# A change to a kernel

A Trainium2 kernel in raw Bass. Each change is traced through the code before it is run; then its result is given, and at the end why.

## The inputs

From the reference program:

~~~python
kernel_name = 'mk_gnn_preln_d4_gnn_r8_c592e9'
~~~

The reference program's inputs, by name, type and shape:

~~~text
x: float32 [2500, 256]
src: int32 [80000]
dst: int32 [80000]
edge_attr_256: float32 [80000, 256]
edge_type_8: int32 [80000]
L0_gnn_W_l: float32 [256, 256]
L0_gnn_W_r: float32 [256, 256]
L0_gnn_b_r: float32 [256]
L1_gnn_W1: float32 [256, 512]
L1_gnn_b1: float32 [512]
L1_gnn_bn_gamma: float32 [512]
L1_gnn_bn_beta: float32 [512]
L1_gnn_W2: float32 [512, 256]
L1_gnn_b2: float32 [256]
L1_gnn_ln_w: float32 [256]
L1_gnn_ln_b: float32 [256]
L1_gnn_gn_w: float32 [256]
L1_gnn_gn_b: float32 [256]
L1_gnn_gn_ms: float32 [256]
L2_gnn_weight: float32 [8, 256, 256]
L2_gnn_bias: float32 [256]
L3_gnn_W: float32 [256, 256]
L3_gnn_a_src: float32 [8, 32]
L3_gnn_a_dst: float32 [8, 32]
L3_gnn_gamma: float32 [256]
L3_gnn_beta: float32 [256]
~~~

## The kernel

This version passes the check below. Parts that the changes do not touch are left out, as marked.

~~~python
from contextlib import ExitStack
import concourse.bass as bass
from concourse import mybir
F32 = mybir.dt.float32
I32 = mybir.dt.int32
F16 = mybir.dt.float16
ALU = mybir.AluOpType
ACT = mybir.ActivationFunctionType
AX = mybir.AxisListType
def gnn_kernel(nc, a, out):
    N, D = a["x"].shape
    E = a["src"].shape[0]
    NW, WN = 20, 125
    GT, TE = 5, 128
    GE = GT * TE
    NG = E // GE
    RING = 5
    CHUNK = 5
    NCH = NG // CHUNK
    WF = WN + 2
    assert NW * WN == N and NG * GE == E and NG % RING == 0 and NG <= 128
    R = a["L2_gnn_weight"].shape[0]
    H, HD = a["L3_gnn_a_src"].shape
    DH = D + H
    CH = CHUNK * H
# ... lines 26 to 29 left out
    BIG = 1e30
# ... lines 31 to 33 left out
    with ExitStack() as ctx:
        def sb(name, shape, dt=F32):
            return ctx.enter_context(nc.sbuf_tensor(name, shape, dt))
        def sem(name):
# ... lines 38 to 47 stand in the diff
        h = sb("h", [WN, NW, D])
        acc = sb("acc", [WN, NW, DH])
        stats = sb("stats", [WN, NW, 6])
# ... lines 51 to 53 left out
        stage = sb("stage", [128, 2 * CHUNK * GT * DH])
        rows_att = stage[:].rearrange("p (r j c) -> p r j c", r=2 * CHUNK, j=GT)
        rows = stage[:, 0:RING * GT * DH].rearrange("p (r j c) -> p r j c", r=RING, j=GT)
        attr = stage[:, RING * GT * DH:RING * GT * (DH + D)].rearrange("p (r j c) -> p r j c", r=RING, j=GT)
        src_idx = sb("src_idx", [128, NG + 2 * CHUNK, GT], I32)
# ... lines 59 to 65 stand in the diff
        ones = sb("ones", [128, 128])
        hT = sb("hT", [128, KD, N])
        scratch = hT[:].rearrange("p k n -> p (k n)")
        onehot_t = scratch[0:WN, 0:GE]
        penalty = scratch[0:WN, GE:2 * GE]
# ... lines 71 to 75 left out
        pieces = stage[0:NG, 0:2 * DH].rearrange("p (t c) -> p t c", t=2)
        piece_sel = stage[0:NG, CHUNK * GT * DH:CHUNK * GT * DH + 2 * N].rearrange("p (t n) -> p t n", t=2)
        dst_k = sb("dst_k", [128, NG, GT])
# ... lines 79 to 82 left out
        s_dst_wide = sb("s_dst_wide", [WN, 2, 2 * CH - H])
        s_src_c = sb("s_src_c", [128, GT, CHUNK, H])
        neg_node = sb("neg_node", [WN, NW])
        piece_max = sb("piece_max", [CH, NCH, 2])
        edges_row = sb("edges_row", [H, NG, 3])
# ... lines 88 to 94 stand in the diff
        z1T = stage[:, 0:KH * N].rearrange("p (k n) -> p k n", k=KH)
        nodes_b = sb("nodes_b", [WN, 2, 2 * D])
        nodesT_b = sb("nodesT_b", [128, 2, 4 * WN])
        onehot = [sb("onehot", [128, GT, WF])[:],
# ... lines 99 to 107 left out
        split = w12[0:WF, 0:CHUNK * DH].rearrange("p (b c) -> p b c", b=CHUNK)
# ... lines 109 to 125 left out
        psum = ctx.enter_context(nc.psum_tensor("psum", [128, 8 * 512], F32))
        bank = [psum[:, 512 * i:512 * i + 512] for i in range(8)]
# ... lines 128 to 134 stand in the diff
        starts_g = stage[0:NG, 7 * GE:8 * GE + 1]
        span_f = sb("span_f", [NG, 6])
        bounds = sb("bounds", [128, NW + RING + 1])
        cmp = sb("cmp", [NG, 2, NW - 1])
        rank = sb("rank", [NG, 7])
        src_g, rel_g, pos_g, win_g, above, inside, order = (scratch[0:NG, GE * k:GE * k + GE] for k in range(7))
# ... lines 141 to 145 left out
        before = sb("before", [128, 128])
# ... lines 147 to 154 left out
        level, run, top = (moves_flat[0:CH, GE * k:GE * k + GE] for k in range(3))
# ... lines 156 to 159 left out
        s_flt, s_lists_t, s_lists = sem("lists_float"), sem("lists_transposed"), sem("lists_ready")
# ... lines 161 to 170 left out
        s_rows = [[sem(f"rows_gathered{l}_{b}") for b in range(RING)] for l in range(3)]
# ... lines 172 to 176 left out
        MM_BASE, EV_BASE = [0, NW, NW, NW + R // 2 * NW], [0, NW, 2 * NW, 2 * NW + R // 2 * NW]
        s_nb, s_nt, s_ntc, s_mm, s_ev = (sem(n) for n in
# ... lines 179 to 182 left out
        s_seen = sem("exponents_seen")
# ... lines 184 to 186 left out
        s_drow, s_pen3 = [sem(f"dst_row_loaded{b}") for b in range(CHUNK)], sem("penalties_loaded")
        s_sel, s_sdst, s_pre, s_lrelu, s_argc, s_expc, s_wt, s_wc, s_msgc = (
            sem(n) for n in ("node_sel_ready", "s_dst_spread", "scores_summed", "scores_leaky", "chunk_exponents", "chunk_exp",
                             "weights_turned", "weights_in_rows", "rows_weighted"))
        s_first, s_more, s_split, s_part = sem("group_summed_first"), sem("window_summed_more"), sem("pieces_split"), [sem(f"piece_written{b}") for b in range(CHUNK)]
        s_max_t, s_max_r, s_piece, s_arg2, s_exp2, s_w2, s_scaled, s_join, s_joined = (
# ... lines 193 to 199 left out
        s_pen, s_pent = sem("starts_ready"), sem("start_table_written")
# ... lines 201 to 206 left out
        def pairs(eng, step):
            for b in range(2):
                step(0, b, True)
            with eng.Fori(1, NW // 2) as i:
                for b in range(2):
                    step(i, b, False)
        def rings(eng, step):
# ... lines 214 to 225 stand in the diff
            first_visit(first)
            with eng.If(eng.snap(end - first) > 1):
                second = nc.s_assert_within(eng.snap(first + 1), 1, NW - 1, skip_runtime_bounds_check_because=why)
                with eng.Fori(second, end) as w:
                    further_visit(w)
        def each_window(eng, g, first_visit, further_visit, by=0):
            visits_of(eng, window_word(eng, g, by), first_visit, further_visit)
        def chunks(eng, step):
            with eng.Fori(0, NCH // 2) as i:
                for p in range(2):
                    step(2 * i + p, i, p, False)
            step(NCH - 1, NCH // 2, 0, True)
        def by_order(eng, when_unsorted, when_sorted):
            eng.wait_ge(s_order, 1)
# ... lines 240 to 246 left out
        class Visits:
            def __init__(self, eng, steps=1):
                self.most = steps * NG * NW + 1
                self.eng, self.reg = eng, eng.alloc_register(f"visits_{nc.next_id()}")
                eng.reg_mov(self.reg, 0)
            def next(self):
                self.eng.reg_add(self.reg, self.reg, 1)
                return self.now()
            def now(self):
                return self.eng.snap(self.reg, min_val=1, max_val=self.most)
# ... lines 257 to 260 left out
        def _(sp):
            for i, n in enumerate(("dst", "src", "edge_type_8")):
                sp.dma_start(raw[:, i, :], a[n].rearrange("(g e) -> g e", e=GE)).then_inc(s_edges, 16)
            sp.dma_start(x[:], a["x"].rearrange("(w p) d -> p w d", p=WN)).then_inc(s_x, 16)
# ... lines 265 to 275 left out
            loads += [(v2[:, i, :], a["L1_gnn_" + n].rearrange("(k p) -> p k", p=128))
                      for i, n in enumerate(("b2", "ln_w", "ln_b", "gn_w", "gn_b", "gn_ms"))]
            assert len(loads) == WEIGHT_LOADS
            with nc.allow_non_contiguous_dma("vectors of a few hundred elements"):
# ... lines 280 to 286 stand in the diff
            with nc.allow_non_contiguous_dma("three numbers a group"):
                sp.dma_start(edge_table, edges_of[:, 0:3]).then_inc(s_edge_t, 16)
            sp.wait_ge(s_edge_t, 16)
            sp.dma_start(edges_row[:].rearrange("p g t -> p (g t)"),
                         edge_table.rearrange("(a g) t -> a (g t)", a=1).broadcast_to([H, 3 * NG])).then_inc(s_edge_row, 16)
            sp.wait_ge(s_h[0], NW)
            sp.dma_start(h_table[0].rearrange("(w p) d -> p w d", p=WN), h[:]).then_inc(s_table[0], 16)
            sp.wait_ge(s_h[1], NW)
            sp.dma_start(h_table[1].rearrange("(w p) d -> p w d", p=WN), h[:]).then_inc(s_table[1], 16)
            attr_h = a["edge_attr_256"].rearrange("(g j p) d -> g p j d", j=GT, p=TE)
            for b in range(RING):
                sp.dma_start(attr[:, b, :, :], attr_h[b, :, :, :]).then_inc(s_attr[b], 16)
            with sp.Fori(0, NG // RING - 1) as i:
                for b in range(RING):
                    sp.wait_ge(s_add, RING * i + b + 1)
# ... lines 302 to 304 left out
            sp.wait_ge(s_z2p, KD * NC)
# ... lines 306 to 309 left out
            def store_xt(i, b, first):
                sp.wait_ge(s_ev, EV_BASE[2] + R // 2 * (2 * i + b + 1))
# ... lines 312 to 315 left out
            def store_hh(i, b, first):
                sp.wait_ge(s_ev, EV_BASE[3] + 2 * i + b + 1)
# ... lines 318 to 320 left out
            sp.wait_ge(s_x_new[3], 1)
            sp.dma_start(out.rearrange("(w p) d -> p w d", p=WN), x[:]).then_inc(s_out, 16)
            sp.wait_ge(s_out, 16)
        @block.gpsimd
        def _(pool):
            nc.gpsimd.memset(ident[:], 0.0)
# ... lines 327 to 332 stand in the diff
            nc.gpsimd.memset(base[:], 0.0)
            nc.gpsimd.iota(tile_iota, [[1, NG * GT]], base=0, channel_multiplier=0, allow_small_or_imprecise_dtypes=True)
            nc.gpsimd.iota(lane_iota, [[1, TE]], base=0, channel_multiplier=0, allow_small_or_imprecise_dtypes=True)
# ... lines 336 to 342 stand in the diff
            nc.gpsimd.affine_select(out=before[:], in_=before[:], compare_op=ALU.is_gt, fill=0.0, base=0,
                                    pattern=[[1, 128]], channel_multiplier=-1)
            nc.gpsimd.affine_select(out=ident[:], in_=ident[:], compare_op=ALU.not_equal, fill=1.0, base=0,
# ... lines 346 to 352 stand in the diff
                for s, n in written:
                    pool.wait_ge(s, n)
                def step(i, b):
                    pool.wait_ge(s_slot[l], RING * i + b + 1)
                    pool.sem_inc(s_begun, 1)
                    for j in range(GT):
                        pool.indirect_dma_start(rows[:, b, j, 0:width], None, table,
                                                bass.IndirectOffsetOnAxis(ap=slot[:, b, j:j + 1], axis=0)
                                                ).then_inc(s_rows[l][b], 16)
# ... lines 362 to 376 left out
            def gather_att(c, i, p, tail):
                for b in range(CHUNK):
                    pool.wait_ge(s_slot[3], CHUNK * c + b + 1)
                    pool.sem_inc(s_begun, 1)
# ... lines 381 to 386 left out
        def _(act):
# ... lines 388 to 394 left out
            def turned(l, blocks):
                def step(i, b, first):
                    act.wait_ge(s_nt, NT_BASE[l] + 2 * i + b + 1)
                    if not first:
                        act.wait_ge(s_mm, MM_BASE[l] + MM_STEPS[l] * (2 * i + b - 1))
                    nc.scalar.activation(nodesT_b[:, b, 0:blocks * WN], bank[b][:, 0:blocks * WN], ACT.Copy
                                         ).then_inc(s_ntc, 1)
# ... lines 402 to 448 left out
            def attention_unsorted():
                visits = Visits(act)
                def visit(w):
                    v = visits.next()
                    act.wait_ge(s_oht, v)
                    nc.scalar.activation(onehot_t[:, 0:4 * TE], bank[0][0:WN, :], ACT.Copy)
                    nc.scalar.activation(onehot_t[:, 4 * TE:], bank[1][0:WN, 0:TE], ACT.Copy).then_inc(s_ohtc, 1)
                    act.wait_ge(s_dec, v)
                    nc.scalar.activation(decay[:], decay[:], ACT.Exp).then_inc(s_dexp, 1)
                    act.wait_ge(s_arg, v)
                    nc.scalar.activation(weight[:], score[:], ACT.Exp).then_inc(s_exp, 1)
                with act.Fori(0, NG) as g:
                    each_window(act, g, visit, visit)
            def attention_sorted():
                visits = Visits(act)
                def load_dst(g, b):
                    act.dma_start(dst_rows[:, b, :], dst_table[bass.ds(g, 1), :].broadcast_to([WN, GE])).then_inc(s_drow[b], 16)
                def load_penalties(c):
                    for b in range(CHUNK):
                        act.dma_start(pen_att[H * b:H * b + H, :],
                                      start_table[bass.ds(CHUNK * c + b, 1), :].broadcast_to([H, GE + 1])).then_inc(s_pen3, 16)
                def select(b, word, loads):
                    act.wait_ge(s_drow[b], 16 * loads)
                    def visit(ahead):
                        def body(w):
                            v = visits.next()
                            act.wait_ge(s_sdst, act.snap(v + 1) if ahead else v)
                            nc.scalar.activation(s_dst_wide[:, b % 2, CH - H:CH], window(s_dst, w), ACT.Copy)
                            nc.scalar.activation(node_sel[:, b % 2, :], dst_rows[:, b, :], ACT.Abs, bias=neg_node[:, bass.ds(w, 1)])
                            act.drain()
                            nc.scalar.activation(node_sel[:, b % 2, :], node_sel[:, b % 2, :], ACT.Relu,
# ... lines 480 to 524 stand in the diff
                        act.dma_start(level2.rearrange("p (c b t) -> p c b t", b=CHUNK, t=2)[:, :, b, :],
                                      max_table[H * b:H * b + H, :].rearrange("p (c t) -> p c t", t=2)).then_inc(s_max_r, 16)
                act.wait_ge(s_arg2, 1)
# ... lines 528 to 534 left out
        def _(pe):
# ... lines 536 to 543 left out
            nc.tensor.transpose(bank[4][0:1, 0:NG], span_f[:, 2:3], ident[0:NG, 0:NG]).then_inc(s_lists_t, 1)
# ... lines 545 to 547 left out
            def turn(l, blocks):
                def step(i, b, first):
                    pe.wait_ge(s_nb, NB_BASE[l] + 2 * i + b + 1)
                    if not first:
                        pe.wait_ge(s_ntc, NTC_BASE[l] + 2 * i + b - 1)
                    for k in range(blocks):
                        last = nc.tensor.transpose(bank[b][:, WN * k:WN * k + WN], nodes_b[:, b, 128 * k:128 * k + 128],
                                                   ident[0:WN, 0:WN])
                    last.then_inc(s_nt, 1)
# ... lines 557 to 567 left out
            def sums(l, width, ready, after=lambda i, b: None):
                visits = Visits(pe)
                nc.tensor.matmul(bank[6][0:WN, 0:width], ident[:, 0:WN], zeros[:, 0:width], start=True, stop=True).then_inc(s_sum[l], 1)
                def step(i, b):
                    def visit(w):
                        pe.wait_ge(s_onehot[l], visits.next())
                        for j in range(GT):
                            last = nc.tensor.matmul(bank[6 + b % 2][0:WN, 0:width], onehot[b % 2][:, j, 0:WN], rows[:, b, j, 0:width],
                                                    start=(j == 0), stop=(j == GT - 1))
                        last.then_inc(s_sum[l], 1)
                    ready(i, b)
                    each_window(pe, RING * i + b, visit, visit, by=int(l == 2))
                    after(i, b)
# ... lines 581 to 592 left out
            def products0(i, b, first):
                pe.wait_ge(s_ntc, NTC_BASE[0] + 2 * i + b + 1)
                if not first:
                    pe.wait_ge(s_ev, EV_BASE[0] + 2 * i + b - 1)
# ... lines 597 to 609 left out
            pe.wait_ge(s_ev, EV_BASE[0] + NW)
            permute(lambda k: ident[:], lambda o, n: zeros[:, 0:n], True, False).then_inc(s_turned, 1)
# ... lines 612 to 617 left out
            permute(lambda k: ident[:], lambda o, n: zeros[:, 0:n], False, True).then_inc(s_turned, 1)
# ... lines 619 to 647 left out
            def out_back(i, b, first):
                pe.wait_ge(s_ob, 2 * i + b + 1)
                if not first:
                    pe.wait_ge(s_ev, EV_BASE[1] + 2 * i + b - 1)
# ... lines 652 to 656 left out
            def products2(i, b, first):
                pe.wait_ge(s_ntc, NTC_BASE[2] + 2 * i + b + 1)
                for q in range(R // 2):
                    if not (first and b == 0):
                        pe.wait_ge(s_ev, EV_BASE[2] + R // 2 * (2 * i + b - 1) + q + 1)
# ... lines 662 to 669 left out
            nc.tensor.transpose(bank[6][0:1, 0:NG], span_f[:, 2:3], ident[0:NG, 0:NG]).then_inc(s_lists_t, 1)
            pe.wait_ge(s_lists, 2)
            sums(2, D, lambda i, b: pe.wait_ge(s_rows[2][b], 16 * GT * (i + 1)))
            def products3(i, b, first):
                pe.wait_ge(s_ntc, NTC_BASE[3] + 2 * i + b + 1)
                if not first:
                    pe.wait_ge(s_ev, EV_BASE[3] + 2 * i + b - 1)
# ... lines 677 to 681 left out
            def attention_unsorted():
                visits, tiles = Visits(pe), Visits(pe, GT)
                def group(b, p):
                    def visit(w):
# ... lines 686 to 690 left out
                        for j in range(GT):
                            pe.wait_ge(s_diag, tiles.next())
# ... lines 693 to 710 left out
            def attention_sorted():
                visits, spreads = Visits(pe), Visits(pe)
                def spread_s_dst(b, word):
                    def visit(first):
                        def body(w):
                            pe.wait_ge(s_sel, spreads.next())
                            for lo, hi in ((0, 512), (512, GE)):
                                last = nc.tensor.matmul(pre[:, lo:hi],
                                                        s_dst_wide[:, b % 2, CH - H - H * b:2 * CH - H - H * b],
                                                        node_sel[:, b % 2, lo:hi], start=first, stop=False)
# ... lines 721 to 759 stand in the diff
                    last = nc.tensor.transpose(second[:, t, :], run2.rearrange("p (g t) -> p g t", t=2)[:, :, t], ident[0:H, 0:H])
                last.then_inc(s_w2, 1)
# ... lines 762 to 771 left out
        def _(dve):
# ... lines 773 to 777 left out
            V.memset(flt[:, 3, GE - 1:GE], 1.0).then_inc(s_flt, 1)
# ... lines 779 to 787 left out
            V.tensor_scalar(starts_g[:, 1:GE], flt[:, 3, 0:GE - 1], -BIG, None, ALU.mult).then_inc(s_pen, 1)
# ... lines 789 to 791 left out
            def span(windows):
# ... lines 793 to 797 left out
                V.tensor_scalar(rank[:, 2:3], rank[:, 1:2], 1.0, 32.0, ALU.add, ALU.mult)
                dve.drain()
                V.tensor_tensor(span_f[:, 2:3], rank[:, 2:3], rank[:, 0:1], ALU.add)
                dve.drain()
# ... lines 802 to 815 stand in the diff
                node = order
            V.tensor_copy(span_f[:, 2:3], span_f[:, 2:3]).then_inc(s_flt, 1)
            dve.wait_ge(s_lists_t, 1)
            for i, t in enumerate((dst_f, src_idx, dst_k)):
                for j in range(GT):
# ... lines 821 to 827 stand in the diff
            V.tensor_reduce(unsorted[:, 0:1], seq[0:1, 2, :], AX.X, ALU.max)
            dve.drain()
# ... lines 830 to 852 left out
            def fill_slot(idx, g, b, l):
                V.tensor_copy(slot[:, b, :], idx[:, bass.ds(g, 1), :].rearrange("p g j -> p (g j)")).then_inc(s_slot[l], 1)
            def onehots(g, w, l, q, nodes=dst_f):
                V.scalar_tensor_tensor(onehot[q][:, :, 0:WN],
# ... lines 857 to 859 left out
                                       ALU.subtract, ALU.is_equal).then_inc(s_onehot[l], 1)
            def onehots_att(g, w, q, nodes, width):
                V.scalar_tensor_tensor(onehot[q][:, :, 0:width],
                                       nodes[:, bass.ds(g, 1), :].rearrange("p g (j n) -> p (g j) n", n=1).broadcast_to([128, GT, width]),
                                       bounds[:, bass.ds(w, 1)],
                                       lane_att[:, 0:width].rearrange("p (j n) -> p j n", j=1).broadcast_to([128, GT, width]),
                                       ALU.subtract, ALU.is_equal).then_inc(s_onehot[3], 1)
            def window_register():
                reg = dve.alloc_register(f"window_{nc.next_id()}")
# ... lines 869 to 872 left out
            def hold(reg, w):
                dve.reg_add(reg, dve.snap(w), 0)
            def sums(l, width, idx, before, after=lambda i, b: None):
                for b in range(RING - 1):
                    fill_slot(idx, b, b, l)
                visits, pending = Visits(dve), window_register()
# ... lines 879 to 881 left out
                def add_pending(b):
                    w = held(pending)
                    dve.drain()
                    dve.wait_ge(s_sum[l], visits.now())
                    V.tensor_tensor(acc[:, bass.ds(w, 1), 0:width].rearrange("p w d -> p (w d)"),
                                    acc[:, bass.ds(w, 1), 0:width].rearrange("p w d -> p (w d)"),
                                    bank[6 + b % 2][0:WN, 0:width], ALU.add)
                def step(i, b):
                    g = RING * i + b
                    last = ring_before(b)
                    before(i, b)
                    def first_visit(w):
                        visits.next()
                        if last % 2 != b % 2:
                            onehots(g, w, l, b % 2, nodes)
                            add_pending(last)
                        else:
                            add_pending(last)
                            onehots(g, w, l, b % 2, nodes)
                        hold(pending, w)
                        fill_slot(idx, g + RING - 1, last, l)
                    def further_visit(w):
                        visits.next()
                        add_pending(b)
                        onehots(g, w, l, b % 2, nodes)
                        hold(pending, w)
                    each_window(dve, g, first_visit, further_visit, by=int(l == 2))
                    after(i, b)
# ... lines 910 to 926 left out
            V.tensor_tensor(share[:], reach[:, 0:NW], reach[:, 1:NW + 1], ALU.subtract).then_inc(s_share, 1)
# ... lines 928 to 972 left out
            V.tensor_copy(inside, pos_g).then_inc(s_digits, 1)
# ... lines 974 to 990 left out
            def take0(i, b, first):
                w = 2 * i + b
                dve.wait_ge(s_mm, MM_BASE[0] + w + 1)
                V.tensor_tensor(prod[:, b, :], bank[2 + b][0:WN, 0:D], bias0[:], ALU.add).then_inc(s_ev, 1)
# ... lines 995 to 1055 left out
            V.tensor_tensor(sc1[:, 1, :], v1[:, 2, :], sc1[:, 1, :], ALU.subtract).then_inc(s_bn, 1)
# ... lines 1057 to 1108 left out
            V.tensor_tensor(t2[:, 7, :], t2[:, 7, :], t2[:, 1, :], ALU.subtract).then_inc(s_fin, 1)
            def take1(i, b, first):
                w = 2 * i + b
                dve.wait_ge(s_obt, w + 1)
                V.tensor_tensor(prod[:, b, :], bank[2 + b][0:WN, 0:D], window(h, w), ALU.add).then_inc(s_ev, 1)
# ... lines 1114 to 1119 left out
            def stage_h(l):
                def step(i, b, first):
                    dve.wait_ge(s_h[l], 2 * i + b + 1)
                    if not first:
                        dve.wait_ge(s_nt, NT_BASE[l] + 2 * i + b - 1)
                    V.tensor_copy(nodes_b[:, b, 0:D], window(h, 2 * i + b)).then_inc(s_nb, 1)
                return step
            def take2(i, b, first):
                if not first:
                    dve.wait_ge(s_xt[b], 16 * i)
                for q in range(R // 2):
                    dve.wait_ge(s_mm, MM_BASE[2] + R // 2 * (2 * i + b) + q + 1)
                    V.tensor_copy(xt_out[:, b, 2 * D * q:2 * D * q + 2 * D], bank[2 + q][0:WN, :]).then_inc(s_ev, 1)
# ... lines 1133 to 1149 left out
            dve.drain()
            span(offset[0:NG, 1:NW])
# ... lines 1152 to 1158 stand in the diff
            V.tensor_tensor(acc[:, :, 0:D], acc[:, :, 0:D], bias_rel[:].rearrange("p (a d) -> p a d", a=1).broadcast_to([WN, NW, D]),
                            ALU.add)
# ... lines 1161 to 1166 left out
            def take3(i, b, first):
# ... lines 1168 to 1177 left out
                V.tensor_reduce(hh_out[:, b, D:DH], prod[:, 0, :].rearrange("p (h d) -> p h d", h=H), AX.X, ALU.add
                                ).then_inc(s_ev, 1)
# ... lines 1180 to 1187 left out
            def attention_unsorted():
                visits, tiles = Visits(dve), Visits(dve, GT)
                V.memset(run_max[:], -BIG)
                dve.drain()
                def group(c, p, i):
                    def run_group(b):
                        g = CHUNK * c + b
                        rows_b = rows_att[:, bass.ds(b + CHUNK * p, 1), :, :].rearrange("p r j c -> p (r j) c")
                        def visit(w):
                            v = visits.next()
                            mine = acc[:, bass.ds(w, 1), :].rearrange("p w d -> p (w d)")
# ... lines 1199 to 1202 left out
                            for j in range(GT):
# ... lines 1204 to 1207 left out
                                dve.wait_ge(s_spread, tiles.next())
# ... lines 1209 to 1225 left out
                            V.tensor_tensor(decay[:], window(run_max, w), node_ref[:, H:2 * H], ALU.subtract).then_inc(s_dec, 1)
# ... lines 1227 to 1252 left out
                        V.tensor_copy(slot[:, bass.ds(b + CHUNK * p, 1), :].rearrange("p g j -> p (g j)"),
                                      src_idx[:, bass.ds(g + 2 * CHUNK, 1), :].rearrange("p g j -> p (g j)")).then_inc(s_slot[3], 1)
                    return run_group
                def step(c, i, p, tail):
                    with dve.Fori(0, CHUNK) as b:
                        group(c, p, i)(b)
                chunks(dve, step)
# ... lines 1260 to 1274 stand in the diff
                    n = level_.shape[1]
                    V.tensor_tensor_scan(run_, penalties[:, 0:n], level_, -BIG, ALU.add, ALU.max)
# ... lines 1277 to 1284 stand in the diff
                    V.tensor_tensor(level, pre, level, ALU.max).then_inc(s_lrelu, 1)
                    dve.drain()
                    dve.wait_ge(s_pen3, 16 * CHUNK * (c + 1))
                    maxima(pen_att, level, run, top)
# ... lines 1289 to 1317 stand in the diff
                V.tensor_tensor(node_of(all_nodes), bounds[0:NG, 0:NW].rearrange("p (w n) -> p w n", n=1).broadcast_to([NG, NW, WN]),
                                lanes[0:NG, 0:WN].rearrange("p (w n) -> p w n", w=1).broadcast_to([NG, NW, WN]), ALU.add)
# ... lines 1320 to 1324 left out
                V.tensor_tensor(top2, level2, top2, ALU.subtract).then_inc(s_arg2, 1)
                dve.wait_ge(s_piece, 16)
# ... lines 1327 to 1330 left out
                V.tensor_tensor(pieces[:, :, D:DH], pieces[:, :, D:DH], second, ALU.mult).then_inc(s_scaled, 1)
                def join(i, b, first):
                    w = 2 * i + b
                    dve.wait_ge(s_join, w + 1)
                    mine = acc[:, bass.ds(w, 1), :].rearrange("p w d -> p (w d)")
                    V.tensor_tensor(mine, mine, bank[5 + b][0:WN, 0:DH], ALU.add).then_inc(s_joined, 1)
# ... lines 1337 to 1387 left out
~~~

## The check

Each version is built for the chip and then run in the instruction-level simulator with its race detector on. The run must end, and the outputs must be finite and agree with the reference within bounds. A version can fail by a data race, a semaphore race, a deadlock, NaN or inf, wrong values, a read of memory that it has not written, or a refusal by the build. The simulator fills memory that was never written with NaN and refuses most reads of bytes that still belong to an earlier tile.

## Change 1, to the kernel above

~~~diff
--- before.py
+++ after.py
@@ -38,10 +38,10 @@
             return ctx.enter_context(nc.semaphore(name))
         h_table = [nc.dram_tensor(f"h_table{l}", (N, D), F32, kind="Internal").ap() for l in range(2)]
         xt_table = nc.dram_tensor("xt_table", (R * N, D), F32, kind="Internal").ap()
-        start_table = nc.dram_tensor("start_table", (NG, GE + 1), F32, kind="Internal").ap()
+        start_table = nc.dram_tensor("start_table", (NG + CHUNK, GE + 1), F32, kind="Internal").ap()
         dst_table = nc.dram_tensor("dst_table", (NG + CHUNK, GE), F32, kind="Internal").ap()
         edge_table = nc.dram_tensor("edge_table", (NG, 3), F32, kind="Internal").ap()
-        part_table = nc.dram_tensor("part_table", (NG, 2 * DH), F32, kind="Internal").ap()
+        part_table = nc.dram_tensor("part_table", (NG + CHUNK, 2 * DH), F32, kind="Internal").ap()
         max_table = nc.dram_tensor("max_table", (CH, 2 * NCH), F32, kind="Internal").ap()
         hh_table = nc.dram_tensor("hh_table", (N, DH), F32, kind="Internal").ap()
         x = sb("x", [WN, NW, D])
@@ -59,7 +59,7 @@
         rel_idx = sb("rel_idx", [128, NG + RING, GT], I32)
         dst_f = sb("dst_f", [128, NG, GT])
         slot = sb("slot", [128, 2 * CHUNK, GT], I32)
-        spans = sb("spans", [1, 2, NG], I32)
+        spans = sb("spans", [1, 2, NG + CHUNK], I32)
         src_f = sb("src_f", [128, NG, GT])
         lanes = sb("lanes", [128, WF])
         ident = sb("ident", [128, 128])
@@ -88,7 +88,7 @@
         edge_pen = sb("edge_pen", [H, 2 * NG + 1])
         unsorted = sb("unsorted", [1, 4])
         unsorted_i = sb("unsorted_i", [1, 1], I32)
-        edges_of = sb("edges_of", [NG, 5])
+        edges_of = sb("edges_of", [NG, 3])
         run_max = sb("run_max", [WN, NW, H])
         decay = sb("decay", [WN, H])
         weight = sb("weight", [128, GT, H])
@@ -128,7 +128,8 @@
         lane_of = bank[5][:, 0:WN]
         lane_att = bank[7][:, 0:WF]
         pre = psum[0:CH, 0:GE]
-        weight_at = bank[4][:, 0:GT * CH].rearrange("p (j b h) -> p j b h", j=GT, b=CHUNK)
+        weight_bank = [bank[2], bank[4]]
+        weight_at = [t[:, 0:GT * CH].rearrange("p (j b h) -> p j b h", j=GT, b=CHUNK) for t in weight_bank]
         second = psum[0:NG, 2048:2048 + 2 * H].rearrange("p (t h) -> p t h", t=2)
         raw = stage[0:NG, 0:3 * GE].bitcast(I32).rearrange("p (a e) -> p a e", a=3)
         flt = stage[0:NG, 3 * GE:7 * GE].rearrange("p (a e) -> p a e", a=4)
@@ -214,12 +215,28 @@
             with eng.Fori(0, NG // RING) as i:
                 for b in range(RING):
                     step(i, b)
-        def window_word(eng, g, by=0):
-            word = eng.value_load(spans[0:1, by, bass.ds(g, 1)], min_val=0, max_val=32 * NW + NW - 1)
+        def decoded(eng, word):
             why = "the list holds windows of nodes"
             first = nc.s_assert_within(eng.snap(word & 31), 0, NW - 1, skip_runtime_bounds_check_because=why)
             end = nc.s_assert_within(eng.snap((word >> 5) & 31), 1, NW, skip_runtime_bounds_check_because=why)
             return first, end
+        def word_of(eng, g, by=0):
+            return eng.value_load(spans[0:1, by, bass.ds(g, 1)], min_val=0, max_val=32 * NW + NW - 1)
+        def window_word(eng, g, by=0):
+            return decoded(eng, word_of(eng, g, by))
+        class Words:
+            def __init__(self, eng):
+                self.eng = eng
+                self.regs = [[eng.alloc_register(f"word_{nc.next_id()}") for _ in range(CHUNK)] for _ in range(2)]
+                for half in self.regs:
+                    for reg in half:
+                        eng.reg_mov(reg, 0)
+            def load(self, c, p):
+                for b in range(CHUNK):
+                    word = word_of(self.eng, CHUNK * c + b)
+                    self.eng.reg_add(self.regs[p][b], self.eng.snap(word), 0)
+            def of(self, p, b):
+                return decoded(self.eng, self.eng.snap(self.regs[p][b], min_val=0, max_val=32 * NW + NW - 1))
         def visits_of(eng, first_end, first_visit, further_visit):
             first, end = first_end
             why = "the list holds windows of nodes"
@@ -280,7 +297,8 @@
                 for dst, src in loads:
                     sp.dma_start(dst, src).then_inc(s_w, 16)
             sp.wait_ge(s_pen, 1)
-            sp.dma_start(start_table, starts_g).then_inc(s_pent, 16)
+            sp.dma_start(start_table[0:NG, :], starts_g).then_inc(s_pent, 16)
+            sp.dma_start(start_table[NG:NG + CHUNK, :], starts_g[0:CHUNK, :]).then_inc(s_pent, 16)
             sp.dma_start(dst_table[0:NG, :], flt[:, 0, :]).then_inc(s_dst_t, 16)
             sp.dma_start(dst_table[NG:NG + CHUNK, :], flt[0:CHUNK, 0, :]).then_inc(s_dst_t, 16)
             sp.wait_ge(s_flt, 2)
@@ -327,6 +345,7 @@
             nc.gpsimd.memset(ones[:], 1.0)
             nc.gpsimd.memset(src_idx[:, NG:, :], 0)
             nc.gpsimd.memset(rel_idx[:, NG:, :], 0)
+            nc.gpsimd.memset(spans[:, :, NG:], 0)
             nc.gpsimd.memset(zeros[:], 0.0)
             nc.gpsimd.iota(place_of_group[:], [[GE - 1, 2]], base=0, channel_multiplier=GE, allow_small_or_imprecise_dtypes=True)
             nc.gpsimd.memset(before[:], 1.0)
@@ -336,7 +355,7 @@
             nc.gpsimd.iota(bounds[:], [[WN, NW + RING + 1]], base=0, channel_multiplier=0, allow_small_or_imprecise_dtypes=True)
             nc.gpsimd.iota(lanes[:, 0:WN], [[1, WN]], base=0, channel_multiplier=0, allow_small_or_imprecise_dtypes=True)
             for t in range(2):
-                nc.gpsimd.memset(lanes[:, WN + t:WN + t + 1], WN + t + 0.5)
+                nc.gpsimd.memset(lanes[:, WN + t:WN + t + 1], (BIG, -BIG)[t])
             nc.gpsimd.iota(neg_node[:], [[-WN, NW]], base=0, channel_multiplier=-1, allow_small_or_imprecise_dtypes=True)
             nc.gpsimd.memset(s_dst_wide[:], 0.0)
             pool.drain()
@@ -346,7 +365,7 @@
                                     pattern=[[-1, 128]], channel_multiplier=1).then_inc(s_const, 1)
             nc.gpsimd.memset(acc[:], 0.0).then_inc(s_zero[0], 1)
             pool.wait_ge(s_lists, 1)
-            pool.wait_ge(s_pent, 16)
+            pool.wait_ge(s_pent, 32)
             pool.wait_ge(s_dst_t, 32)
             nc.gpsimd.memset(rows[:, :, :, D:D + 1], 1.0).then_inc(s_zero[0], 1)
             def gathers(l, table, width, written):
@@ -480,45 +499,55 @@
                                                  bias=ones[0:WN, 0:1], scale=-1.0).then_inc(s_sel, 1)
                         return body
                     visits_of(act, word, visit(b == 0), visit(True))
-                def take_split(c, b):
-                    act.wait_ge(s_first, CHUNK * c + b + 1)
-                    act.wait_ge(s_part[b], 16 * (c + 1))
-                    nc.scalar.activation(split[96:WF, b, :], bank[5 + b % 2][96:WF, 0:DH], ACT.Copy).then_inc(s_split, 1)
-                    act.wait_ge(s_split, CHUNK * c + b + 1)
-                    act.dma_start(part_table[bass.ds(CHUNK * c + b, 1), :].rearrange("a (t c) -> (a t) c", t=2),
+                def store_piece(c, b):
+                    act.dma_start(part_table[bass.ds(CHUNK * c + CHUNK + b, 1), :].rearrange("a (t c) -> (a t) c", t=2),
                                   split[WN:WF, b, :]).then_inc(s_part[b], 16)
-                act.wait_ge(s_ev, EV_BASE[3] + NW)
-                for b in range(CHUNK):
-                    act.sem_inc(s_part[b], 16)
-                    load_dst(b, b)
-                load_penalties(0)
-                for b in range(CHUNK):
-                    select(b, window_word(act, b), 1)
-                    act.wait_ge(s_sel, visits.now())
-                    load_dst(CHUNK + b, b)
-                def step(c, i, p, tail):
-                    words = None if tail else [window_word(act, CHUNK * c + CHUNK + b) for b in range(CHUNK)]
+                def scores(c, i, p):
                     act.wait_ge(s_half[p], 16 * GT * CHUNK * (i + 1))
                     nc.scalar.activation(s_src_c[:], rows_att[:, CHUNK * p:CHUNK * p + CHUNK, :, D:DH].rearrange("p b j h -> p j b h"),
                                          ACT.Copy).then_inc(s_srcc, 1)
+                    words.load(c + 1, 1 - p)
                     act.wait_ge(s_argc, c + 1)
                     nc.scalar.activation(run, top, ACT.Exp).then_inc(s_expc, 1)
-                    if not tail:
-                        load_penalties(c + 1)
+                    load_penalties(c + 1)
+                words = Words(act)
+                act.wait_ge(s_ev, EV_BASE[3] + NW)
+                for b in range(CHUNK - 2):
+                    act.sem_inc(s_part[b], 16)
+                for b in range(CHUNK):
+                    load_dst(b, b)
+                load_penalties(0)
+                words.load(0, 0)
+                for b in range(CHUNK):
+                    select(b, words.of(0, b), 1)
+                    act.wait_ge(s_sel, visits.now())
+                    load_dst(CHUNK + b, b)
+                scores(0, 0, 0)
+                def step(c, i, p, tail):
                     act.wait_ge(s_wt, c + 1)
                     nc.scalar.activation(rows_att[:, CHUNK * p:CHUNK * p + CHUNK, :, D:DH].rearrange("p b j h -> p j b h"),
-                                         weight_at, ACT.Copy).then_inc(s_wc, 1)
-                    for b in range(CHUNK):
-                        take_split(c, b)
-                        if not tail:
-                            select(b, words[b], c + 2)
+                                         weight_at[p], ACT.Copy).then_inc(s_wc, 1)
+                    if not tail:
+                        for b in range(CHUNK):
+                            select(b, words.of(1 - p, b), c + 2)
                             act.wait_ge(s_sel, visits.now())
                             load_dst(CHUNK * c + 2 * CHUNK + b, b)
+                        scores(c + 1, i + p, 1 - p)
+                    act.wait_ge(s_split, CHUNK * c + CHUNK - 2)
+                    act.sem_inc(s_seen, 1)
+                    for b in (CHUNK - 2, CHUNK - 1):
+                        store_piece(c - 1, b)
+                    for b in range(CHUNK - 2):
+                        store_piece(c, b)
                 chunks(act, step)
+                act.wait_ge(s_pen3, 16 * CHUNK * (NCH + 1))
+                act.wait_ge(s_split, NG)
+                for b in (CHUNK - 2, CHUNK - 1):
+                    store_piece(NCH - 1, b)
                 act.dma_start(max_table, piece_max[:].rearrange("p c t -> p (c t)")).then_inc(s_max_t, 16)
                 for b in range(CHUNK):
                     act.wait_ge(s_part[b], 16 * (NCH + 1))
-                act.dma_start(pieces.rearrange("p t c -> p (t c)"), part_table).then_inc(s_piece, 16)
+                act.dma_start(pieces.rearrange("p t c -> p (t c)"), part_table[CHUNK:CHUNK + NG, :]).then_inc(s_piece, 16)
                 act.wait_ge(s_max_t, 16)
                 with nc.allow_non_contiguous_dma("pairs of maxima"):
                     for b in range(CHUNK):
@@ -721,39 +750,46 @@
                             last.then_inc(s_sdst, 1)
                         return body
                     visits_of(pe, word, visit(b == 0), visit(False))
-                def sum_group(b, p, word, c):
+                def sum_group(c, p, b):
+                    q = (CHUNK * p + b) % 2
                     def visit(done):
                         def body(w):
                             pe.wait_ge(s_onehot[3], visits.next())
                             for j in range(GT):
-                                last = nc.tensor.matmul(bank[5 + b % 2][0:WF, 0:DH], onehot[b % 2][:, j, :], rows_att[:, CHUNK * p + b, j, :],
+                                last = nc.tensor.matmul(bank[5 + q][0:WF, 0:DH], onehot[q][:, j, :], rows_att[:, CHUNK * p + b, j, :],
                                                         start=(j == 0), stop=(j == GT - 1))
                             last.then_inc(done, 1)
                         return body
                     pe.wait_ge(s_msgc, CHUNK * c + b + 1)
-                    visits_of(pe, word, visit(s_first), visit(s_more))
-                pe.sem_inc(s_sdst, 2)
-                pe.sem_inc(s_more, 1)
-                for b in range(CHUNK):
-                    spread_s_dst(b, window_word(pe, b))
-                def step(c, i, p, tail):
-                    words = [window_word(pe, CHUNK * c + b) for b in range(CHUNK)]
-                    ahead = None if tail else [window_word(pe, CHUNK * c + CHUNK + b) for b in range(CHUNK)]
+                    visits_of(pe, words.of(p, b), visit(s_first), visit(s_more))
+                def add_s_src(c):
                     pe.wait_ge(s_srcc, c + 1)
                     for j in range(GT):
                         last = nc.tensor.matmul(pre[:, TE * j:TE * j + TE], s_src_c[:, j, :, :].rearrange("p b h -> p (b h)"), ident[:],
                                                 start=False, stop=(j >= 3))
                     last.then_inc(s_pre, 1)
+                words = Words(pe)
+                words.load(0, 0)
+                pe.sem_inc(s_sdst, 2)
+                pe.sem_inc(s_more, 1)
+                for b in range(CHUNK):
+                    spread_s_dst(b, words.of(0, b))
+                add_s_src(0)
+                def step(c, i, p, tail):
+                    words.load(c + 1, 1 - p)
                     pe.wait_ge(s_expc, c + 1)
                     pe.sem_inc(s_seen, 1)
                     for j in range(GT):
-                        last = nc.tensor.transpose(bank[4][:, CH * j:CH * j + CH], run[:, TE * j:TE * j + TE], ident[0:CH, 0:CH])
+                        last = nc.tensor.transpose(weight_bank[p][:, CH * j:CH * j + CH], run[:, TE * j:TE * j + TE], ident[0:CH, 0:CH])
                     last.then_inc(s_wt, 1)
                     pe.wait_ge(s_lrelu, c + 1)
-                    for b in range(CHUNK):
-                        sum_group(b, p, words[b], c)
+                    for b, spread in enumerate(((0, 1), (2, 3), (4,), (), ())):
+                        sum_group(c, p, b)
                         if not tail:
-                            spread_s_dst(b, ahead[b])
+                            for k in spread:
+                                spread_s_dst(k, words.of(1 - p, k))
+                            if 4 in spread:
+                                add_s_src(c + 1)
                 chunks(pe, step)
                 pe.wait_ge(s_exp2, 1)
                 for t in range(2):
@@ -802,14 +838,12 @@
             span(bounds[0:NG, 1:NW])
             V.tensor_copy(edges_of[:, 0:2], span_f[:, 0:2])
             V.tensor_copy(edges_of[:, 2:3], rank[:, 6:7])
-            V.tensor_scalar(edges_of[:, 3:4], rank[:, 0:1], float(WN), WN + 0.5, ALU.mult, ALU.add)
-            V.tensor_scalar(edges_of[:, 4:5], rank[:, 0:1], float(WN), WN + 1.5, ALU.mult, ALU.add)
             dve.drain()
             node = flt[:, 0, :]
             for t in range(2):
                 V.tensor_scalar(above, node, edges_of[:, t:t + 1], None, ALU.is_equal)
                 dve.drain()
-                V.scalar_tensor_tensor(inside, node, edges_of[:, 3 + t:4 + t], above, ALU.subtract, ALU.mult)
+                V.scalar_tensor_tensor(inside, node, (BIG, -BIG)[t], above, ALU.subtract, ALU.mult)
                 dve.drain()
                 V.tensor_tensor((order, flt[:, 3, :])[t], node, inside, ALU.subtract)
                 dve.drain()
@@ -821,7 +855,7 @@
                     q = i * GT + j
                     V.tensor_copy(t[:, 0:NG, j], bank[q // 4][:, 128 * (q % 4):128 * (q % 4) + NG])
             dve.wait_ge(s_lists_t, 2)
-            V.tensor_copy(spans[0:1, 0, :], bank[4][0:1, 0:NG]).then_inc(s_lists, 1)
+            V.tensor_copy(spans[0:1, 0, 0:NG], bank[4][0:1, 0:NG]).then_inc(s_lists, 1)
             dve.wait_ge(s_edge_row, 16)
             seq = edges_row[:].rearrange("p g t -> p t g")
             V.tensor_tensor(edge_pen[0:1, 0:NG - 1], seq[0:1, 1, 0:NG - 1], seq[0:1, 0, 1:NG], ALU.is_gt)
@@ -1152,7 +1186,7 @@
             V.tensor_copy(span_f[:, 0:1], span_f[:, 0:1]).then_inc(s_flt, 1)
             staged_and_taken(stage_h(2), take2)
             dve.wait_ge(s_lists_t, 3)
-            V.tensor_copy(spans[0:1, 1, :], bank[6][0:1, 0:NG]).then_inc(s_lists, 1)
+            V.tensor_copy(spans[0:1, 1, 0:NG], bank[6][0:1, 0:NG]).then_inc(s_lists, 1)
             dve.wait_ge(s_lists, 2)
             sums(2, D, rel_idx, lambda i, b: None)
             dve.drain()
@@ -1260,15 +1294,21 @@
             def attention_sorted():
                 visits, more, pending = Visits(dve), Visits(dve), window_register()
                 more.next()
-                def add_pending(g, b):
+                def add_pending(c, b, p, closing):
+                    q = (CHUNK * p + b) % 2
                     w = held(pending)
                     seen = more.now()
-                    done = dve.snap(g + 1)
+                    done, stored = dve.snap(CHUNK * c + b + 1), dve.snap(16 * (c + 1))
                     dve.drain()
-                    dve.wait_ge(s_split, done)
+                    dve.wait_ge(s_first, done)
                     dve.wait_ge(s_more, seen)
                     mine = acc[:, bass.ds(w, 1), :].rearrange("p w d -> p (w d)")
-                    V.tensor_tensor(mine, mine, bank[5 + b % 2][0:WN, 0:DH], ALU.add)
+                    V.tensor_tensor(mine, mine, bank[5 + q][0:WN, 0:DH], ALU.add)
+                    dve.wait_ge(s_part[b], stored)
+                    last = V.tensor_copy(split[96:WF, b, :], bank[5 + q][96:WF, 0:DH])
+                    if closing:
+                        last.then_inc(s_split, 1)
+                        fill_slot(src_idx, CHUNK * c + b + 2 * CHUNK, CHUNK * p + b, 3)
                 def backwards(t):
                     return t[:, ::-1]
                 def maxima(penalties, level_, run_, top_):
@@ -1277,8 +1317,7 @@
                     dve.drain()
                     V.tensor_tensor_scan(backwards(top_), backwards(penalties[:, 1:n + 1]), backwards(run_), -BIG, ALU.add, ALU.max)
                     dve.drain()
-                def step(c, i, p, tail):
-                    words = [window_word(dve, CHUNK * c + b) for b in range(CHUNK)]
+                def scores(c):
                     dve.wait_ge(s_pre, c + 1)
                     V.tensor_scalar(level, pre, SLOPE, None, ALU.mult)
                     dve.drain()
@@ -1289,29 +1328,44 @@
                     V.tensor_copy(piece_max[:, bass.ds(c, 1), :].rearrange("p c t -> p (c t)"), top[:, ::GE - 1])
                     dve.drain()
                     V.tensor_tensor(top, level, top, ALU.subtract).then_inc(s_argc, 1)
+                words = Words(dve)
+                words.load(0, 0)
+                scores(0)
+                def group(c, p, b, before):
+                    q = (CHUNK * p + b) % 2
+                    def first_visit(w):
+                        onehots_att(CHUNK * c + b, w, q, dst_k, WF)
+                        if b == 0:
+                            dve.wait_ge(s_wc, c + 1)
+                        mine = rows_att[:, CHUNK * p + b, :, 0:D].rearrange("p j (h d) -> p j h d", h=H)
+                        V.tensor_tensor(mine, mine,
+                                        weight_at[p][:, :, b, :].rearrange("p j (h e) -> p j h e", e=1).broadcast_to([128, GT, H, HD]),
+                                        ALU.mult).then_inc(s_msgc, 1)
+                        if before:
+                            add_pending(*before, True)
+                        hold(pending, w)
+                    def further_visit(w):
+                        add_pending(c, b, p, False)
+                        more.next()
+                        onehots_att(CHUNK * c + b, w, q, dst_k, WF)
+                        hold(pending, w)
+                    visits_of(dve, words.of(p, b), first_visit, further_visit)
+                def step(c, i, p, before, tail):
                     for b in range(CHUNK):
-                        g = CHUNK * c + b
-                        def first_visit(w):
-                            onehots_att(g, w, b % 2, dst_k, WF)
-                            if b == 0:
-                                dve.wait_ge(s_wc, c + 1)
-                            mine = rows_att[:, CHUNK * p + b, :, 0:D].rearrange("p j (h d) -> p j h d", h=H)
-                            V.tensor_tensor(mine, mine,
-                                            weight_at[:, :, b, :].rearrange("p j (h e) -> p j h e", e=1).broadcast_to([128, GT, H, HD]),
-                                            ALU.mult).then_inc(s_msgc, 1)
-                            if b:
-                                add_pending(g - 1, b - 1)
-                                fill_slot(src_idx, g - 1 + 2 * CHUNK, CHUNK * p + b - 1, 3)
-                            hold(pending, w)
-                        def further_visit(w):
-                            add_pending(g, b)
-                            more.next()
-                            onehots_att(g, w, b % 2, dst_k, WF)
-                            hold(pending, w)
-                        visits_of(dve, words[b], first_visit, further_visit)
-                    add_pending(CHUNK * c + CHUNK - 1, CHUNK - 1)
-                    fill_slot(src_idx, CHUNK * c + CHUNK - 1 + 2 * CHUNK, CHUNK * p + CHUNK - 1, 3)
-                chunks(dve, step)
+                        group(c, p, b, before)
+                        before = (c, b, p)
+                        if b == 2 and not tail:
+                            add_pending(*before, True)
+                            before = None
+                            words.load(c + 1, 1 - p)
+                            scores(c + 1)
+                step(0, 0, 0, None, False)
+                with dve.Fori(0, NCH // 2 - 1) as i:
+                    step(2 * i + 1, i, 1, (2 * i, CHUNK - 1, 0), False)
+                    step(2 * i + 2, i, 0, (2 * i + 1, CHUNK - 1, 1), False)
+                step(NCH - 2, NCH // 2 - 1, 1, (NCH - 3, CHUNK - 1, 0), False)
+                step(NCH - 1, NCH // 2, 0, (NCH - 2, CHUNK - 1, 1), True)
+                add_pending(NCH - 1, CHUNK - 1, 0, True)
                 node_of = lambda t: t.rearrange("p (w n) -> p w n", w=NW)
                 for b in range(CHUNK):
                     dve.wait_ge(s_drow[b], 16 * (NCH + 1))
~~~

### Trace

1. Hunks in order.
 - DRAM `start_table` and `part_table` grow by CHUNK=5 rows, each of the two lists in `spans` by 5 words.
 - `edges_of` shrinks to 3 columns.
 - `weight_at` becomes two views, bank 2 for p=0 and bank 4 for p=1.
 - A `Words` class holds ten registers per engine.
 - SP stores `start_table` in two DMAs on `s_pent`, and Pool waits 32.
 - Pool clears the `spans` tail. The last two lanes become BIG and -BIG.
 - ACT gains `scores`, a chunk ahead, and `store_piece`. `take_split` goes, with its waits on `s_first` and `s_part`.
 - PE interleaves `sum_group` with spreads and `add_s_src(c + 1)`.
 - DVE copies the pieces into `split`, closes groups, and runs `scores` a chunk ahead.

2. Lanes. `inside = (node - BIG) * above`, then `node - inside`. For a marked edge, node-1e30 rounds to -1e30 (nodes are below 2500), and node+1e30 rounds to 1e30. Unmarked edges give a zero and stay. For t=1 a marked edge becomes -BIG; one already at BIG is not equal to the last node. In `onehots_att`, BIG minus `bounds` is still BIG, so it equals lane 125 in every window, not just the first. Does any printed line still read `edges_of[:, 3:5]`? Only the removed ones. The fill of `lane_att` (bank 7) is left out; a copy or identity product keeps 1e30.

3. Does copying rows 125 and 126 on every visit double a piece? Each visit's matmul uses `start=(j == 0)`, so the bank holds one complete piece sum per visit. `tensor_copy(split[96:WF, b, :], ...)` overwrites it with the same value, and only the closing copy increments `s_split`. Closed: no doubling. PSUM to SBUF on VectorE from partition 96 is legal, with one PSUM input.

4. `start_table`: row 5c+b at c=NCH is NG+b, inside NG+5, written by the second DMA from `starts_g[0:CHUNK, :]`. Pool waits for the full 32 before `rows` is overwritten, which is the total of both DMAs. The Trainium skill warns that only the full count means that all data landed; 32 is the full count.

5. `s_pen3`: `load_penalties(0)`, then one load per `scores(c)`, c=0..NCH-1, gives NCH+1 loads of 80. ACT ends on `16 * CHUNK * (NCH + 1)`. Load c+1 is issued after `s_argc >= c+1`, which DVE raises after `maxima(pen_att, ...)`, so `pen_att` is not overwritten early and DVE's wait of 80(c+1) cannot be met by later loads.

6. `Words`. ACT: `load(0,0)`, then `scores(0,0,0)` loads chunk 1 into half 1. Step 0 selects with `of(1, b)`. `scores(1, 0, 1)` loads chunk 2 into half 0; step 1 (p=1) uses `of(0, b)`. PE loads c+1 into 1-p at step start, and sums with `of(p, b)`. DVE loads after group 2 into 1-p while groups 3 and 4 use p. The last load of ACT and of PE reads words NG..NG+4, zeroed by Pool's `memset(spans[:, :, NG:], 0)` ahead of its `s_const` increment. Closed.

7. `s_half` in `scores(c+1, i + p, 1 - p)`: from c=0 (i=0,p=0) this is i=0,p=1; from c=1 (i=0,p=1) it is i=1,p=0; from c=NCH-2 it is i=NCH//2,p=0. All match c+1=2i+p. The chunk c+1 gathers need closings up to (c-1,4), which DVE makes in group 0 of chunk c. Closed, with no wait on itself.

8. DVE loop: step 0; the Fori covers 1..NCH-3; then NCH-2 and NCH-1. NCH is odd, as `chunks` implies, so p follows parity. q=(5p+b)%2 gives 0,1,0,1,0 then 1,0,1,0,1: banks 5 and 6 alternate across chunk edges. `onehots_att` for group g overwrites the buffer of g-2, closed during g-1 (or right after, at b=2) by `wait_ge(s_first, done)` and `s_more`. Closed.

9. `s_part`. b<3: preset 16, each store adds 16. DVE's c=0 wait of 16 passes; c=1 needs 32, supplied by `store_piece(0, b)`. b=3,4: no preset; ACT step 0 issues `store_piece(-1, b)` to rows 3 and 4, giving 16, which DVE needs for the first closing of group 3. The final total is 16(NCH+1) for every b. Row is 5c+5+b, so `part_table[CHUNK:CHUNK + NG]` skips the dummy rows. The dummy source is `split`, a view of `w12`; its allocation and load are left out, though its name and place mark weights loaded earlier.
 Is 5(c-1)+5+b with c=0 an illegal index? Its value is b.

10. Circular wait? In step c:
 - ACT waits `s_wt`, raises `s_wc`, selects chunk c+1, does `scores(c+1)`, then waits `s_split >= 5c+3`.
 - PE does sum 0, spreads 0 and 1, sum 1, spreads 2 and 3, sum 2, spread 4, `add_s_src(c+1)`, sums 3 and 4.
 - DVE does groups 0, 1, 2, closes 2 (`s_split`=5c+3), then `scores(c+1)`.

 Select 2 needs spread 0, which needs only sum 0; sum 0 needs `s_wc`. Closing 2 needs sum 2, after spread 3, which needs select 3, which ACT does without DVE's closing 2 or `scores(c+1)`. `s_pre` needs `s_srcc >= c+2`, raised by ACT before its `s_argc` wait. Then DVE's `s_argc` releases ACT, `s_split` is already 5c+3, and the stores satisfy group 3's closing wait. No cycle.

11. Tail: no spreads or scores. DVE closes group 2 inside group 3's first visit, so `s_split` reaches 5(NCH-1)+3. ACT then stores (NCH-2,3), raising `s_part[3]` to 16·NCH, which group 4's closing needs. The last `add_pending` gives NG, and ACT stores the final two. No stall.

12. PSUM overlap. PE's transposes for chunk c+1 go to the other weight bank than DVE's groups 3 and 4 read. They also wait for `s_expc`. Bank 2 was `products3` output; ACT waits `s_ev, EV_BASE[3] + NW` before anything that leads to `s_expc`. `pre` in banks 0 and 1: spreads for c+1 start after `s_lrelu >= c+1`, so DVE has finished reading chunk c's scores. DVE reads chunk c+1's `pre` after `s_pre`, while PE is in banks 5 and 6. ACT and DVE read `weight_at[p]` in turn through `s_wc`. Closed.

13. SBUF hazards. `run` is rewritten by DVE's `maxima` for c+1 after `s_wc >= c+1`, which follows `s_wt`, the end of PE's read. `s_src_c` is rewritten after `s_argc >= c+1`, which follows `s_pre`. `split[b]` is written only after the store of its earlier contents fills `s_part[b]`. `acc` and `split` are drained before each `add_pending`. `s_seen` gains a second incrementer; no printed line waits on it. Closed.

14. Forecast: nothing printed fails. The riskiest new access is DVE's copy into `split[96:WF, b, :]` beside ACT's store of the same slot, closed by `dve.wait_ge(s_part[b], stored)` on one side and the `s_split` waits on the other. The residue is the unseen `w12` and `lane_att` lines. A pass is expected.

Verdict before the run: it passes the check (chance of passing: 82 in 100).

### Result

The version passed the check. It also gave the right result on a Trainium2 chip.

## Why change 1 passed

A near version failed with a semaphore race:

~~~text
SemaphoreRace: The program ends on core 0 but no engine of the core is ordered after these semaphore increments. Wait for each on core 0 before the program ends (a plain Pool drain also waits for Pool's own DMAs):
  semaphore $189 penalties_loaded: Activation (I-2808) (incremented it to 2016), Activation (I-2813) (incremented it to 2032), Activation (I-2818) (incremented it to 2048), 1 more, and last Activation (I-2828) (incremented it to 2080)
~~~

From that version to this one:

~~~diff
--- before.py
+++ after.py
@@ -541,4 +541,5 @@
                         store_piece(c, b)
                 chunks(act, step)
+                act.wait_ge(s_pen3, 16 * CHUNK * (NCH + 1))
                 act.wait_ge(s_split, NG)
                 for b in (CHUNK - 2, CHUNK - 1):
~~~

The easiest place to break was the penalty load that now runs one chunk past the end. The old loop had `if not tail:` before `load_penalties(c + 1)`. The new `scores` calls it unconditionally, so c=24 issues a load for chunk 25 that no score uses.

The message's last value, 2080, equals `16 * CHUNK * (NCH + 1)`, which is 80 × 26 with NCH = 25. DVE's last wait is `dve.wait_ge(s_pen3, 16 * CHUNK * (c + 1))` at c=24, which is 2000. The five increments from 2016 to 2080 therefore have no waiter unless Activation waits itself.

The differing line, `act.wait_ge(s_pen3, 16 * CHUNK * (NCH + 1))`, is that waiter. Without it the near version was refused for exactly those increments of `penalties_loaded`. The rule, that an engine must be ordered after increments like these, made by DMA loads, before the program ends, comes from the message.

The load's data is harmless: rows 125 to 129 lie inside `start_table`, now `NG + CHUNK` rows, and `sp.dma_start(start_table[NG:NG + CHUNK, :], starts_g[0:CHUNK, :])` writes them. What the near version would do on a chip was not run.

The trace in hindsight. The forecast was right. Step 5 decided it: it counted NCH+1 loads of 80 and quoted the Activation wait for all of them. It did not say that this is the only wait covering the last 80.

Step 11 is false in "raising `s_part[3]` to 16·NCH, which group 4's closing needs". The value, 400, is right, but group 3's closing needs it; that closing is made in group 4's first visit, and group 4's own closing waits on `s_part[4]`.

Step 14 ranked the `split` copy riskiest; the near run shows the unused last load was a real risk too.

Steps 2, 9 and 12 rested in part on left-out lines (`lane_att`, `w12`, `products3`); the pass settles those doubts for this version.

To carry over. When a change moves loads one iteration ahead and drops the tail guard, compare the semaphore's final count with the largest wait on it, and check that some engine waits for the surplus loads before the program ends.
